# A change to a kernel

A Trainium2 kernel in raw Bass. Each change is traced through the code before it is run; then its result is given, and at the end why.

## The inputs

From the reference program:

~~~python
kernel_name = 'mk_gnn_ffn_d2_gnn_r16_ba2c1b'
~~~

The reference program's inputs, by name, type and shape:

~~~text
x: float32 [3125, 512]
src: int32 [50000]
dst: int32 [50000]
L0_gnn_Ws: float32 [8, 512, 64]
L0_gnn_Wb: float32 [8, 64]
L0_gnn_a_w: float32 [8, 128]
L0_gnn_a_b: float32 [8]
L0_ffn_Wr: float32 [512, 8]
L0_ffn_W1: float32 [8, 512, 128]
L0_ffn_b1: float32 [8, 128]
L0_ffn_W2: float32 [8, 128, 512]
L0_ffn_b2: float32 [8, 512]
L1_gnn_W_l: float32 [512, 512]
L1_gnn_W_r: float32 [512, 512]
L1_gnn_b: float32 [512]
L1_ffn_gate_w: float32 [64, 512]
L1_ffn_w1: float32 [64, 512, 256]
L1_ffn_w3: float32 [64, 512, 256]
L1_ffn_w2: float32 [64, 256, 512]
L1_ffn_sw1: float32 [512, 512]
L1_ffn_sw3: float32 [512, 512]
L1_ffn_sw2: float32 [512, 512]
~~~

## The kernel

This version passes the check below. Parts that the changes do not touch are left out, as marked.

~~~python
from contextlib import ExitStack
import numpy as np
import concourse.bass as bass
from concourse import mybir
ALU = mybir.AluOpType
ACT = mybir.ActivationFunctionType
AX = mybir.AxisListType
F32 = mybir.dt.float32
BF16 = mybir.dt.bfloat16
I32 = mybir.dt.int32
U32 = mybir.dt.uint32
ds = bass.ds
P = 128
N = 3125
D = 512
# ... lines 16 to 20 left out
H0 = 8
HD = D // H0
SUP = 2
# ... lines 24 to 28 left out
HC = HD + 1
RW = H0 * HC + 2
# ... lines 31 to 69 left out
def wait(eng, sem, value):
    if not isinstance(value, int) or value > 0:
        eng.wait_ge(sem, value)
# ... lines 73 to 91 left out
    def ps(self, name, shape, dt=F32):
        return self.ctx.enter_context(self.nc.psum_tensor(f"{self.name}_{name}", shape, dt))
# ... lines 94 to 134 left out
        ch, vv = Chain(v, self.stat, n * 2), self.nc.vector
# ... lines 136 to 140 left out
        ch, vv = Chain(v, self.inv, n), self.nc.vector
# ... lines 142 to 149 left out
def build(nc, a, out):
# ... lines 151 to 163 left out
    with ExitStack() as top:
        sb = lambda name, shape, dt=F32: top.enter_context(nc.sbuf_tensor(name, shape, dt))
        K = Shared()
        K.ident = sb("ident", [P, P])
        K.iota = sb("iota", [P, P])
        K.ones = sb("ones", [P, P])
        K.part = sb("part", [P, 1])
        K.src = sb("src_of_item", [P, NIT * SUP], I32)
        K.rel = sb("rel_of_item", [P, NIT * SUP])
        K.blk = sb("blk_of_item", [1, NIT], I32)
        K.src1 = sb("src_of_tile", [P, NIT1], I32)
        K.nrel1 = sb("negrel_of_tile", [P, NIT1])
        K.blk1 = sb("blk_of_tile", [1, NIT1], I32)
        K.rdeg = sb("rdeg", [P, NT, 1])
        K.a3 = sb("a3", [P, NT, 3, H0], BF16)
# ... lines 179 to 201 left out
def phase_first(nc, K, a, tab0, esrc, edst, reld, pend, pqd, acc):
# ... lines 203 to 208 left out
    with Phase(nc, "fi") as p:
        w = p.sb("w", [P, KT, H0 * HC + H0])
        aw = p.sb("aw", [P, H0, 2 * HD])
        prod = p.sb("prod", [P, 2, 2, H0, HD])
# ... lines 213 to 297 left out
        def _(g):
# ... lines 299 to 301 left out
            nc.gpsimd.iota(srow[:], [[1, NSUP]], base=0, channel_multiplier=0,
                           allow_small_or_imprecise_dtypes=True).then_inc(firsts, 1)
            for j in range(3):
                nc.gpsimd.iota(ip[:, j, :], [[NI2, 2]], base=j - 1, channel_multiplier=1,
                               allow_small_or_imprecise_dtypes=True).then_inc(firsts, 1)
            nc.gpsimd.memset(K.ident[:], 0.0).then_inc(idz, 1)
            nc.gpsimd.iota(srow1[:], [[1, NET]], base=0, channel_multiplier=0,
                           allow_small_or_imprecise_dtypes=True).then_inc(firsts, 1)
            nc.gpsimd.iota(ip1[:], [[NI4, LQ]], base=0, channel_multiplier=1,
                           allow_small_or_imprecise_dtypes=True).then_inc(firsts, 1)
            nc.gpsimd.iota(K.iota[:], [[1, P]], base=0, channel_multiplier=0,
                           allow_small_or_imprecise_dtypes=True).then_inc(consts, 1)
            nc.gpsimd.iota(K.part[:], [[0, 1]], base=0, channel_multiplier=1,
                           allow_small_or_imprecise_dtypes=True).then_inc(consts, 1)
            g.wait_ge(idz, 1)
            nc.gpsimd.affine_select(out=K.ident[:], in_=K.ident[:], compare_op=ALU.not_equal, fill=1.0,
# ... lines 318 to 331 left out
        def _(s):
            s.dma_start(aw[:].rearrange("p h d -> p (h d)"),
                        a["L0_gnn_a_w"].rearrange("h d -> (h d)").partition_broadcast(P)).then_inc(awl, 16)
            for kt in range(KT):
                s.dma_start(w[:, kt, 0:H0 * HC].rearrange("p (h c) -> p h c", c=HC)[:, :, 0:HD],
                            a["L0_gnn_Ws"][:, kt * P:(kt + 1) * P, :].rearrange("h p d -> p h d")).then_inc(wk[kt], 16)
            s.dma_start(wb[:, :, 0:HD], a["L0_gnn_Wb"].partition_broadcast(P)).then_inc(wl, 16)
# ... lines 339 to 361 left out
        def _(c):
            c.dma_start(flat(edst[1])[0:E], a["dst"]).then_inc(edge, 16)
            c.dma_start(flat(esrc)[0:E], a["src"]).then_inc(edge, 16)
            rows = lambda t: t.rearrange("(s e) -> s e", e=SUP * P)
            for t, lo, src in ((edst[0], 1, 0), (edst[2], 0, 1)):
                c.dma_start(rows(flat(t)[lo:lo + WHOLE]), rows(a["dst"][src:src + WHOLE])).then_inc(edge, 16)
                c.dma_start(flat(t)[lo + WHOLE:lo + WHOLE + E - src - WHOLE].unsqueeze(0),
                            a["dst"][src + WHOLE:E].unsqueeze(0)).then_inc(edge, 16)
            c.wait_ge(padr, 3)
            for t, lo, hi, v in ((esrc, E, ESLOT, 0), (edst[1], E, ESLOT, 1), (edst[0], 0, 1, 2), (edst[0], E + 1, ESLOT, 1),
                                 (edst[2], E - 1, ESLOT - 1, 1), (edst[2], ESLOT - 1, ESLOT, 2)):
                c.dma_start(flat(t)[lo:hi].unsqueeze(0), pad[:, v, 0:hi - lo]).then_inc(edge, 16)
# ... lines 374 to 381 left out
            for n in range(NT + 2):
# ... lines 383 to 391 left out
                if 0 <= m < NT:
# ... lines 393 to 397 left out
                    nc.scalar.activation(xT[:, m % 2, :], psT[m % 2][:], ACT.Copy).then_inc(copied, 1)
        @b.tensor
        def _(t):
            tens = nc.tensor
            id2 = K.ident[0:NI2, 0:NI2]
            t.wait_ge(consts, 4)
            for n in range(NT + 1):
                if n < NT:
                    t.wait_ge(normed, n + 1)
                    wait(t, copied, n - 1)
                    for kt in range(KT):
                        ins = tens.transpose(psT[n % 2][:, kt * P:(kt + 1) * P], xn[:, n % 2, kt * P:(kt + 1) * P], K.ident[:])
# ... lines 410 to 434 left out
                if n == LIST_AT + 4:
                    t.wait_ge(counted1, 2)
                    for q in range(LQ):
                        ins = tens.matmul(psY[0:1, q * NI4:(q + 1) * NI4], bcol1[:, q:q + 1], K.ident[0:NI4, 0:NI4],
                                          start=True, stop=True)
                    ins.then_inc(blocks1, 1)
                if n == LIST_AT + 9:
                    t.wait_ge(reldone1, 1)
                    t.wait_ge(blkread1, 1)
                    for q in range(LQ):
                        cols = slice(q * NI4, (q + 1) * NI4)
                        tens.transpose(psX[:, cols], df1[:, q, 0, :], K.ident[0:NI4, 0:NI4])
                        ins = tens.transpose(psY[:, cols], nr1[:, q, :], K.ident[0:NI4, 0:NI4])
# ... lines 448 to 458 left out
        def _(v):
# ... lines 460 to 465 left out
            def scores_of(kt):
                src = (w[:, kt, 0:H0 * HC].rearrange("p (h c) -> p h c", c=HC) if kt < KT else wb[:])[:, :, 0:HD]
                wc(vv.tensor_tensor(prod[:, kt % 2], src.unsqueeze(1).to_broadcast([P, 2, H0, HD]), halves, ALU.mult))
                own = w[:, kt, 0:H0 * HC].rearrange("p (h c) -> p h c", c=HC)[:, :, HD:HC] if kt < KT else wb[:, :, HD:HC]
# ... lines 470 to 483 left out
            def counts():
# ... lines 485 to 493 left out
                ch(vv.tensor_tensor(dup[:, 0], cnt[:, 0], cnt[:, 1], ALU.is_equal))
                ch(vv.tensor_tensor(dup[:, 1], cnt[:, 1], cnt[:, 2], ALU.is_equal))
# ... lines 496 to 538 left out
                ch(vv.tensor_copy(K.a3[:, lo:hi, 1, :], r_))
                ch(vv.tensor_tensor(r_, r_, K.a3[:, lo:hi, 1, :], ALU.subtract))
                ch(vv.tensor_copy(K.a3[:, lo:hi, 2, :], r_))
            def items():
                v.wait_ge(itemt, 1)
                for q in range(2):
                    ps_of = lambda t: t[:, q * SUP * NI2:(q + 1) * SUP * NI2].rearrange("p (h i) -> p i h", h=SUP)
                    to = slice(q * SUP * NI2, (q + 1) * SUP * NI2)
                    vv.tensor_copy(K.src[:, to].rearrange("p (i h) -> p i h", h=SUP), ps_of(psX))
                    ins = vv.tensor_copy(K.rel[:, to].rearrange("p (i h) -> p i h", h=SUP), ps_of(psY))
                ins.then_inc(itemsd, 1)
            def tile_list(part):
                if part == 0:
                    v.wait_ge(levels1, 1)
                    for q in range(LQ):
                        ch(vv.tensor_scalar(junk1[:], psX[0:NI4, 0:NET], ip1[:, q:q + 1], 0.0, ALU.is_lt, ALU.add,
                                            accum_out=cnt1[:, q:q + 1]))
                    vv.tensor_copy(cnti1[:], cnt1[:]).then_inc(counted1, 1)
                    vv.tensor_tensor(bcol1[:], ip1[:], cnt1[:], ALU.subtract).then_inc(counted1, 1)
                    v.wait_ge(counted1, 2)
                    ch(vv.tensor_scalar(pb1[:], bcol1[:], float(P), None, ALU.mult))
                if part == 4:
                    v.wait_ge(blocks1, 1)
                    vv.tensor_copy(K.blk1[:], psY[0:1, 0:NIT1]).then_inc(blkread1, 1)
                    v.wait_ge(got1, LQ * 2 * 16)
                    ch(vv.tensor_copy(df1[:], di1[:]))
                if part == 5:
                    for q in range(LQ):
                        ins = vv.tensor_scalar(nr1[:, q], df1[:, q, 1], -1.0, pb1[:, q:q + 1], ALU.mult, ALU.add)
                    ins.then_inc(reldone1, 1)
                if part == 9:
                    v.wait_ge(itemt1, 1)
                    vv.tensor_copy(K.src1[:], psX[:, 0:NIT1])
                    vv.tensor_copy(K.nrel1[:], psY[:, 0:NIT1])
            v.wait_ge(awl, 16)
            columns(0)
            columns(1)
            for n in range(NT + 3):
                if n == READY_AT:
                    columns(2)
                    columns(3).then_inc(wready, 1)
                    levels_of()
                    biases()
                if n == READY_AT + 1:
                    counts()
                if n < NT:
                    v.wait_ge(xl[n % FX], (n // FX) * 16 + 16)
                    ln.stats(v, n, n % 2, xt[:, n % FX, :])
                m = n - 1
                if 0 <= m < NT:
                    ln.finish(v, m, m % 2, normed)
                m = n - 3
                if 0 <= m < NT:
                    v.wait_ge(projected, m + 1)
                    wait(v, st[m % RB], 16 * (m // RB))
                    vv.tensor_tensor(row[:, m % RB, 0:H0 * HC].rearrange("p (g c) -> p g c", g=2), psS[m % 2][:, :, 0:HB],
                                     wb[:].rearrange("p (g h) c -> p g (h c)", g=2), ALU.add)
                    vv.tensor_tensor(score[:, m, :], psS[m % 2][:, 1, HB:HB + H0], cst[:], ALU.add).then_inc(kept, 1)
                if EDGE_AT <= n < EDGE_AT + 6:
                    edges(n - EDGE_AT)
                if n == EDGE_AT + 7:
                    items()
                if LIST_AT + 3 <= n <= LIST_AT + 12:
                    tile_list(n - LIST_AT - 3)
                if 1 <= n < NT:
                    vv.memset(acc[:, n - 1, :], 0.0)
                if n == NT + 2 - LATE:
                    spread_scores(0, NT - LATE)
            spread_scores(NT - LATE, NT)
            vv.memset(acc[:, NT - 1:NT, :], 0.0).then_inc(cleared, 1)
            v.wait_ge(cleared, 1)
# ... lines 610 to 623 stand in the diff
    def step_of(g, k):
        return GS[g] - 6 + k if GI[g - 1] == max(GI) else min(GS[g] - 3 + k, GS[g] - 1)
    def runs(g):
        j, out = 0, []
        while j < tiles(g):
            r = (GS[g] * SUP + j) % RING
            k = min(tiles(g) - j, RING - r)
            out.append((r, j, k))
            j += k
        return out
    with Phase(nc, "g0") as p:
        LV = 2 * H0 * TG + 2
        G = p.sb("G", [P, RING, RW])
        oh = p.sb("oh", [P, OR, SUP, P])
        ot = p.sb("ot", [P, 2, TG * P], BF16)
        pen = p.sb("pen", [P, 2, 4, P])
        pq = p.sb("pq", [1, 5, LV])
        V = p.sb("V", [1, 5, LV])
        C = p.sb("C", [1, LV])
        pqr = p.sb("pqr", [1, 2, NIT * SUP])
        z = p.sb("z", [P, TG, H0])
        zz = p.sb("zz", [P, P])
        F = p.sb("F", [P, P])
        B = p.sb("B", [P, P])
        df = p.sb("df", [P, P])
        pT = p.sb("pT", [P, P])
        mn = p.sb("mn", [1, H0])
# ... lines 651 to 664 stand in the diff
        rl = p.sem("rl")
        start = p.sem("start")
        od = p.sem("od")
        td = p.sem("td")
        tr = p.sem("tr")
        zch = p.sem("zch")
        zd = p.sem("zd")
        zt = p.sem("zt")
        fch = p.sem("fch")
        fb = p.sem("fb")
        ct = p.sem("ct")
        cch = p.sem("cch")
        cr = p.sem("cr")
        dmd = p.sem("dmd")
        fxd = p.sem("fxd")
        ci = p.sem("ci")
        mch = p.sem("mch")
        dd = p.sem("dd")
        pe = p.sem("pe")
        pt = p.sem("pt")
        pc = p.sem("pc")
        ft = p.sem("ft")
        scl = p.sem("scl")
        ready = p.sem("ready")
        scaled = p.sem("scaled")
        summed = p.sem("summed")
        added = p.sem("added")
        b = p.block(K.counted)
        vb = lambda g: 2 if g == 0 else g % 2 + (3 if GI[g] < max(GI) else 0)
        fwd = lambda T: slice(0, H0 * T)
        bwd = lambda T: slice(H0 * T + 1, 2 * H0 * T + 1)
        heads = lambda t: t.rearrange("o (h j) -> o h j", h=H0)
        PL = 16 * (H0 + 2)
        @b.sync
        def _(s):
            s.dma_start(pqr[:], pqd.rearrange("d t -> (d t)").unsqueeze(0).rearrange("o (d t) -> o d t", d=2)).then_inc(rl, 16)
            for g in range(NG):
                u, T, t0 = g % 2, tiles(g), GS[g] * SUP
                wait(s, td, g - 1)
                s.dma_start(ot[:, u, 0:T * P], reld.rearrange("i e -> (i e)")[t0 * P:(t0 + T) * P]
                            .partition_broadcast(P)).then_inc(ol[u], 16)
                wait(s, dd, g - 1)
                for h in range(H0):
                    s.dma_start(pen[h * T:(h + 1) * T, u], pend[t0:t0 + T]).then_inc(pl[u], 16)
                s.wait_ge(start, 1)
                s.dma_start(heads(pq[:, vb(g), fwd(T)])[:, :, 1:T],
                            pqd[0:1, t0:t0 + T - 1].unsqueeze(1).to_broadcast([1, H0, T - 1])).then_inc(pl[u], 16)
                s.dma_start(heads(pq[:, vb(g), bwd(T)])[:, :, 0:T - 1],
                            pqd[1:2, t0 + 1:t0 + T].unsqueeze(1).to_broadcast([1, H0, T - 1])).then_inc(pl[u], 16)
        @b.gpsimd
        def _(q):
            for g in range(NG):
                for j in range(GS[g] * SUP, GS[g + 1] * SUP):
                    wait(q, summed, (j - RING) // SUP + 1)
                    q.indirect_dma_start(G[:, j % RING, :], None, tab0,
                                         bass.IndirectOffsetOnAxis(K.src[:, j:j + 1], 0)).then_inc(gs[g % 3], 16)
        @b.tensor
        def _(t):
            tens = nc.tensor
            def targets(g, i):
                u = g % 2
# ... lines 726 to 731 stand in the diff
                    ins = tens.matmul(psD[:, j * 3 * H0:(j + 1) * 3 * H0], ot[:, u, j * P:(j + 1) * P],
                                      K.a3[:, ds(blk, 1), :, :].rearrange("p o c h -> p (o c h)"), start=True, stop=True)
                if i == GS[g + 1] - 1:
                    ins.then_inc(td, 1)
            def turn_scores(g):
                n = H0 * tiles(g)
                t.wait_ge(zd, g + 1)
                wait(t, dd, g)
                wait(t, pc, g)
                tens.transpose(psZ[0:n, :], zz[:, 0:n], K.ident[:]).then_inc(zt, 1)
# ... lines 742 to 747 stand in the diff
                T = tiles(g)
                n = H0 * T
                t.wait_ge(cr, g + 1)
                t.wait_ge(cch, 2 + 4 * g - (g == NG - 1))
                tens.transpose(psI[0:n, 0:1], C[:, fwd(T)], K.ident[0:1, 0:1])
                tens.transpose(psI[0:n, 1:2], C[:, bwd(T)], K.ident[0:1, 0:1]).then_inc(ci, 1)
# ... lines 754 to 760 stand in the diff
                wait(t, scl, g - 1)
                tens.matmul(psF, K.ones[0:1, :], K.ones[0:1, 0:H0], start=True, stop=False)
# ... lines 763 to 774 stand in the diff
                                          start=(h == 0), stop=(h == SUP - 1))
                ins.then_inc(summed, 1)
            t.wait_ge(start, 1)
            for i in range(GS[0], GS[1]):
                targets(0, i)
            turn_scores(0)
            turn_ends(0)
            turn_carries(0)
            turn_weights(0)
            for i in range(GS[1], GS[2]):
                targets(1, i)
            for n in range(NIT):
                for g in range(1, NG):
                    if n == step_of(g, 0):
                        turn_scores(g)
                    if n == step_of(g, 1):
                        turn_ends(g)
                    if n == step_of(g, 2):
                        turn_carries(g)
                    if n == min(step_of(g, 4), GS[g] - 1):
                        turn_weights(g)
                item(n)
                for g in range(2, NG):
                    k = n - max(GS[g] - LEAD, GS[g - 1] - 4)
                    if 0 <= k < GI[g] // 2:
                        targets(g, GS[g] + 2 * k)
                        targets(g, GS[g] + 2 * k + 1)
        @b.scalar
        def _(c):
            sc = nc.scalar
            def weights(g):
                T = tiles(g)
                n = H0 * T
                if g:
                    c.wait_ge(dmd, g)
                    wait(c, ft, g - 1)
                    sc.activation(fx[:], dm[:], ACT.Exp).then_inc(fxd, 1)
                c.wait_ge(dd, g + 1)
                wait(c, pt, g)
                sc.activation(pT[0:n, :], df[0:n, :], ACT.Exp).then_inc(pe, 1)
            def hand_out(g):
                n = H0 * tiles(g)
# ... lines 817 to 823 stand in the diff
                    r = (n * SUP + h) % RING
                    for hd in range(HV, H0):
                        x = G[:, r, hd * HC:hd * HC + HD]
                        ins = sc.activation(x, x, ACT.Copy, scale=G[:, r, hd * HC + HD:(hd + 1) * HC])
                ins.then_inc(scaled, 1)
            weights(0)
            hand_out(0)
            for n in range(NIT):
                for g in range(NG):
                    if g and n == min(step_of(g, 4), GS[g] - 1):
                        weights(g)
                    if g and n == min(step_of(g, 5), GS[g] - 1):
                        hand_out(g)
                    if n == GS[g]:
                        c.wait_ge(pc, g + 1)
                scale(n)
        @b.vector
        def _(v):
            vv = nc.vector
            kz, kf, kc, km = Chain(v, zch), Chain(v, fch), Chain(v, cch), Chain(v, mch)
            vv.memset(V[:], -BIG)
            vv.memset(neg[:], -1.0)
            vv.memset(pq[:], -BIG).then_inc(start, 1)
            v.wait_ge(start, 1)
            def scores(g):
# ... lines 849 to 855 stand in the diff
                v.wait_ge(gs[g % 3], 16 * sum(tiles(j) for j in range(g % 3, g + 1, 3)))
                for r, o, k in runs(g):
                    ins = vv.tensor_tensor(z[:, o:o + k, :], z[:, o:o + k, :],
                                           G[:, r:r + k, 0:H0 * HC].rearrange("p t (h c) -> p t h c", c=HC)[:, :, :, HD],
                                           ALU.add)
                kz(ins)
                wait(v, zt, g)
                vv.scalar_tensor_tensor(zz[:, 0:n].rearrange("p (h t) -> p t h", h=H0), z[:, 0:T, :], 0.2, z[:, 0:T, :],
                                        ALU.mult, ALU.max).then_inc(zd, 1)
            def scans(g):
                u, n = g % 2, H0 * tiles(g)
                v.wait_ge(pl[u], PL * (g // 2) + PL)
                v.wait_ge(zt, g + 1)
                kf(vv.tensor_tensor_scan(F[0:n, :], pen[0:n, u, 0, :], psZ[0:n, :], -BIG, ALU.add, ALU.max))
                vv.tensor_tensor_scan(B[0:n, ::-1], pen[0:n, u, 2, ::-1], F[0:n, ::-1], -BIG, ALU.add, ALU.max).then_inc(fb, 1)
            def carries(g):
                T, w_, t0 = tiles(g), vb(g), GS[g] * SUP
                n = H0 * T
# ... lines 874 to 880 stand in the diff
                                      -BIG, ALU.add, ALU.max).then_inc(cr, 1)
                v.wait_ge(cr, g + 1)
                if g == 0:
                    v.wait_ge(rl, 16)
                if g:
                    came = heads(V[:, w_, fwd(T)])[:, :, 0]
                    kc(vv.scalar_tensor_tensor(mn[:], heads(C[:, bwd(T)])[:, :, 0], pqr[:, 1, t0:t0 + 1], firsts[:, :, 0],
                                               ALU.add, ALU.max))
                    kc(vv.tensor_tensor(mn[:], mn[:], came, ALU.max))
                    wait(v, fxd, g - 1)
                    vv.tensor_tensor(dm[:], came, mn[:], ALU.subtract).then_inc(dmd, 1)
                if g + 1 < NG:
                    kc(vv.scalar_tensor_tensor(heads(V[:, vb(g + 1), fwd(tiles(g + 1))])[:, :, 0], heads(C[:, fwd(T)])[:, :, T - 1],
                                               pqr[:, 0, t0 + T - 1:t0 + T], lasts[:, :, T - 1], ALU.add, ALU.max))
            def merge(g):
                u, n = g % 2, H0 * tiles(g)
                v.wait_ge(ci, g + 1)
                km(vv.scalar_tensor_tensor(B[0:n, :], pen[0:n, u, 1, :], psI[0:n, 0:1], B[0:n, :], ALU.add, ALU.max))
                km(vv.scalar_tensor_tensor(B[0:n, :], pen[0:n, u, 3, :], psI[0:n, 1:2], B[0:n, :], ALU.add, ALU.max))
                wait(v, pe, g)
# ... lines 901 to 924 stand in the diff
                    v.wait_ge(scl, g)
                v.wait_ge(summed, n + 1)
                a1 = acc[:, ds(blk, 1), :].rearrange("p o (f c) -> p (o f) c", f=2)
                vv.tensor_tensor(a1, a1, psA[u][:, :, 0:HW], ALU.add).then_inc(added, 1)
            def turned_onehots(g):
                u, n = g % 2, tiles(g) * P
                v.wait_ge(ol[u], 16 * (g // 2) + 16)
                vv.tensor_scalar(ot[:, u, 0:n], ot[:, u, 0:n], K.part[:], None, ALU.is_equal).then_inc(od, 1)
            turned_onehots(0)
            scores(0)
            scans(0)
            turned_onehots(1)
            carries(0)
            merge(0)
            for n in range(NIT + 2):
                for g in range(1, NG):
                    if n == step_of(g, 0):
                        scores(g)
                    if n == step_of(g, 1):
                        scans(g)
                    if n == step_of(g, 2):
                        carries(g)
                    if n == step_of(g, 3):
                        merge(g)
                if n < NIT:
                    prep(n)
                for g in range(2, NG):
                    if n == max(GS[g] - LEAD, GS[g - 1] - 4):
                        turned_onehots(g)
                if n >= 2:
                    add(n - 2)
            v.wait_ge(added, NIT)
MR = 20
MO = 8
MB = 4
MT = 4
OWN_AT = NIT1 // NT
def phase_mean(nc, K, table, acc, a, own, s13, s2):
    with Phase(nc, "g1") as p:
        G = p.sb("G", [P, MR, D])
        oh = p.sb("oh", [P, MO, P])
        far = p.sb("far", [P, MT, P])
        wr = p.sb("wr", [P, KT, D])
        bb = p.sb("bb", [P, D])
        xr = p.sb("xr", [P, 2, D])
        xrT = p.sb("xrT", [P, 2, D])
        psA = [p.ps(f"psA{u}", [P, D]) for u in range(MB)]
        psU = [p.ps(f"psU{u}", [P, D]) for u in range(2)]
        psP = [p.ps(f"psP{u}", [P, D]) for u in range(2)]
        got = [p.gather_sem(f"got{q}") for q in range(MR)]
        apart = p.sem("apart")
        ready = p.sem("ready")
        summed = p.sem("summed")
        added = p.sem("added")
        zero = p.sem("zero")
        wl = p.sem("wl")
        early = p.sem("early")
        xl = [p.sem(f"xl{u}") for u in range(2)]
        turned = p.sem("turned")
        copied = p.sem("copied")
        prod = p.sem("prod")
        kept = p.sem("kept")
        b = p.block(K.counted)
        def own_tile(n, at):
            i, r = divmod(n, OWN_AT)
            return i if r == at and i < NT else None
        @b.gpsimd
        def _(g):
            for n in range(NIT1):
                wait(g, summed, n - MR + 1)
                g.indirect_dma_start(G[:, n % MR, :], None, table,
                                     bass.IndirectOffsetOnAxis(K.src1[:, n:n + 1], 0)).then_inc(got[n % MR], 16)
        @b.sync
        def _(s):
            s.dma_start(wr[:], a["L1_gnn_W_r"].rearrange("(k p) d -> p k d", p=P)).then_inc(wl, 16)
            s.dma_start(bb[:], a["L1_gnn_b"].partition_broadcast(P)).then_inc(wl, 16)
            for i in range(NT):
                wait(s, turned, i - 1)
                s.dma_start(xr[:, i % 2, :], table[i * P:(i + 1) * P, :]).then_inc(xl[i % 2], 16)
            s.dma_start(s2[:], a["L1_gnn_W_l"].rearrange("(k p) d -> p k d", p=P)).then_inc(early, 16)
            s.dma_start(s13[0:E1, 0, 0, :], a["L1_ffn_gate_w"]).then_inc(early, 16)
            s.wait_ge(early, 32)
        @b.scalar
        def _(c):
            sc = nc.scalar
            def distance(n):
                wait(c, ready, n - MT + 1)
                sc.activation(far[:, n % MT, :], K.iota[:], ACT.Abs, bias=K.nrel1[:, n:n + 1]).then_inc(apart, 1)
            def onehot(n):
                c.wait_ge(apart, n + 1)
                wait(c, summed, n - MO + 1)
                sc.activation(oh[:, n % MO, :], far[:, n % MT, :], ACT.Relu, bias=K.ones[:, 0:1],
                              scale=-1.0).then_inc(ready, 1)
            distance(0)
            for n in range(NIT1):
                if n + 1 < NIT1:
                    distance(n + 1)
                onehot(n)
                i = own_tile(n, 9)
                if i is not None:
                    c.wait_ge(turned, i + 1)
                    wait(c, prod, i - 1)
                    sc.activation(xrT[:, i % 2, :], psU[i % 2][:], ACT.Copy).then_inc(copied, 1)
        @b.tensor
        def _(t):
            tens = nc.tensor
            def item(n):
                t.wait_ge(ready, n + 1)
                t.wait_ge(got[n % MR], (n // MR) * 16 + 16)
                wait(t, added, n - MB + 1)
                for kt in range(KT):
                    cols = slice(kt * P, (kt + 1) * P)
                    ins = tens.matmul(psA[n % MB][:, cols], G[:, n % MR, cols], oh[:, n % MO, :], start=True, stop=True)
                ins.then_inc(summed, 1)
            def turn(i):
# ... lines 1040 to 1042 left out
                for kt in range(KT):
                    ins = tens.transpose(psU[u][:, kt * P:(kt + 1) * P], xr[:, u, kt * P:(kt + 1) * P], K.ident[:])
                ins.then_inc(turned, 1)
            def product(i):
# ... lines 1047 to 1049 left out
                for kt in range(KT):
                    ins = tens.matmul(psP[u][:], xrT[:, u, kt * P:(kt + 1) * P], wr[:, kt, :],
# ... lines 1052 to 1061 left out
        def _(v):
            vv = nc.vector
            vv.memset(acc[:], 0.0).then_inc(zero, 1)
            def add(n):
# ... lines 1066 to 1068 left out
                wait(v, added, n)
                v.wait_ge(summed, n + 1)
                a1 = acc[:, ds(blk, 1), :].rearrange("p o d -> p (o d)")
                vv.tensor_tensor(a1, a1, psA[n % MB][:], ALU.add).then_inc(added, 1)
            def keep(i):
                v.wait_ge(prod, i + 1)
                vv.tensor_tensor(own[:, i, :], psP[i % 2][:], bb[:], ALU.add).then_inc(kept, 1)
# ... lines 1076 to 1081 left out
            v.wait_ge(added, NIT1)
# ... lines 1083 to 1088 left out
def phase_attend(nc, K, a, acc, xmid, tab1, lg):
# ... lines 1090 to 1095 left out
    with Phase(nc, "at") as p:
# ... lines 1097 to 1111 left out
        psM = p.ps("psM", [P, D])
# ... lines 1113 to 1116 left out
        summed = p.sem("summed")
# ... lines 1118 to 1131 left out
        def _(s):
# ... lines 1133 to 1137 left out
            for n in range(NT + NB):
                if n < NT:
                    s.wait_ge(summed, n + 1)
# ... lines 1141 to 1149 left out
        def _(g):
            for n in range(NT):
                g.wait_ge(xl[n], 16)
                g.wait_ge(meaned, n + 1)
                nc.gpsimd.tensor_tensor(x1[:, n, :], x1[:, n, :], mean[:, n % TB, :], ALU.add).then_inc(summed, 1)
        @b.scalar
        def _(c):
            c.wait_ge(epsd, 1)
            def turn(n):
# ... lines 1159 to 1162 left out
                nc.scalar.activation(xnT[:, j % 2, :, o:o + P], psT[n % TP][:].rearrange("p (k t) -> p k t", k=KT),
                                     ACT.Copy).then_inc(copied, 1)
            def logits(j):
                c.wait_ge(prod, j + 1)
                wait(c, lturned, j - 1)
                nc.scalar.activation(lT[:, j % 2, 0:ATG[j] * P], psL[j % 2][0:E0, 0:ATG[j] * P],
                                     ACT.Copy).then_inc(lcopied, 1)
# ... lines 1170 to 1187 left out
        def _(t):
            t.wait_ge(wl, 16)
            def turn_back(j):
                t.wait_ge(lcopied, j + 1)
                for n in range(starts[j], ends[j]):
                    o = (n - starts[j]) * P
                    ins = nc.tensor.transpose(psM[:, n * E0:(n + 1) * E0], lT[:, j % 2, o:o + P], K.ident[0:E0, 0:E0])
# ... lines 1195 to 1204 left out
            for n in range(NT + KT + 3):
                if n < NT:
                    t.wait_ge(normed, n + 1)
                    wait(t, copied, n - TP + 1)
                    for kt in range(KT):
                        ins = nc.tensor.transpose(psT[n % TP][:, kt * P:(kt + 1) * P], xn[:, n % NB, kt * P:(kt + 1) * P],
                                                  K.ident[:])
# ... lines 1212 to 1218 left out
        def _(v):
# ... lines 1220 to 1224 left out
            d(vv.tensor_scalar(den[:], cols[:, :, :, HD], 1e-30, None, ALU.max))
            d(vv.reciprocal(den[:], den[:]))
            def mean_of(n):
                wait(v, summed, n - TB + 1)
                vv.tensor_tensor(mean[:, n % TB, :].rearrange("p (h d) -> p h d", h=H0),
                                 acc[:, n, 0:H0 * HC].rearrange("p (h c) -> p h c", c=HC)[:, :, 0:HD],
                                 den[:, n, :].unsqueeze(2).to_broadcast([P, H0, HD]), ALU.mult).then_inc(meaned, 1)
            def stats(n):
                v.wait_ge(summed, n + 1)
# ... lines 1234 to 1260 left out
            vv.tensor_copy(lg[:].rearrange("p t e -> p (t e)"), psM[:, 0:NT * E0])
# ... lines 1262 to 1284 left out
def phase_route0(nc, K, lg, tab1, a, ew):
# ... lines 1286 to 1293 left out
    with Phase(nc, "r0") as p:
# ... lines 1295 to 1335 left out
        ps = [p.ps(f"ps{u}", [P, D]) for u in range(4)]
        psC = [p.ps(f"psC{u}", [P, D]) for u in range(2)]
        g1 = p.sem("g1"); gs = p.sem("gs"); gf = p.sem("gf"); vch = p.sem("vch"); tv = p.sem("tv"); vt = p.sem("vt")
        ex = p.sem("ex"); xe = p.sem("xe"); od = p.sem("od"); os_ = p.sem("os")
        lc = p.sem("lc"); cs = p.sem("cs"); cd = p.sem("cd"); dd = p.sem("dd"); st = p.sem("st"); ws = p.sem("ws")
        b = p.block(K.counted)
        @b.gpsimd
        def _(g):
            nc.gpsimd.iota(tio[:], [[1, NT], [0, E0]], base=0, channel_multiplier=0,
# ... lines 1345 to 1356 left out
        def _(c):
# ... lines 1358 to 1360 left out
            nc.scalar.activation(ob[:, 0].rearrange("p s w -> p (s w)"), obm[:].rearrange("p s w -> p (s w)"), ACT.Copy,
                                 scale=K.part[:]).then_inc(os_, 1)
        @b.tensor
        def _(t):
# ... lines 1365 to 1367 left out
            tens.transpose(ps[0][0:E0, 0:P], m8[:], K.ident[:]).then_inc(vt, 1)
# ... lines 1369 to 1373 left out
            tens.transpose(ps[3][:, 0:P], vf[:, 0:P], K.ident[:])
            tens.transpose(ps[3][0:HI, P:2 * P], vf[:, P:W], K.ident[:]).then_inc(vt, 1)
            def count(n, k, u):
                t.wait_ge(cs, n + 1)
                tens.matmul(psC[u][:, 0:NC], same[:], cnt[:], start=True, stop=True).then_inc(cd, 1)
# ... lines 1379 to 1389 left out
            tens.transpose(ps[2][:, 0:P], rk[:, 0, :], K.ident[:])
            tens.transpose(ps[2][:, P:W], rk[0:HI, 1, :], K.ident[0:HI, 0:HI]).then_inc(vt, 1)
# ... lines 1392 to 1398 left out
            t.wait_ge(dd, 1)
# ... lines 1400 to 1402 left out
        def _(v):
# ... lines 1404 to 1406 left out
            bc = lambda t: t.unsqueeze(1).to_broadcast([P, NT, E0])
            ch(vv.tensor_reduce(pv[:], K.ident[:, 0:TAIL], AX.X, ALU.add))
# ... lines 1409 to 1413 left out
            ch(vv.tensor_reduce(e8[:], K.ident[:].rearrange("p (a e) -> p e a", e=E0), AX.X, ALU.add))
            v.wait_ge(vt, 1)
            ch(vv.tensor_reduce(m1[:], ps[0][0:E0, 0:P], AX.X, ALU.max))
            vv.tensor_scalar(dg[:], K.ident[0:E0, 0:E0], m1[:], None, ALU.mult).then_inc(tv, 1)
            vv.tensor_copy(same[:].rearrange("p (a e) -> p a e", e=E0),
                           e8[:].unsqueeze(1).to_broadcast([P, S, E0])).then_inc(gs, 1)
# ... lines 1420 to 1422 left out
            vv.tensor_copy(nth[:], K.iota[:, 1:S + 1])
# ... lines 1424 to 1434 left out
            vv.tensor_reduce(e16[:], K.ident[:].rearrange("p (e a) -> p e a", a=S), AX.X, ALU.add)
            vv.tensor_reduce(half[:], K.ident[:].rearrange("p (e c a) -> p e c a", c=2, a=S // 2), AX.X, ALU.add)
            vv.tensor_reduce(low[:], K.ident[:].rearrange("p (e a) -> p a e", a=S // 2), AX.X, ALU.add)
# ... lines 1438 to 1442 left out
            def step(n, k, u):
                c = Chain(v, lc, n * 3)
                c(vv.tensor_tensor(cand[:], thr[:].bitcast(I32).to_broadcast([P, NC]), inc_[:], ALU.bitwise_or))
# ... lines 1446 to 1451 left out
                c(vv.scalar_tensor_tensor(msk[:], psC[u][:, 0:NC], CAP0 - 0.5, cand[:].bitcast(F32), ALU.is_gt, ALU.mult))
# ... lines 1453 to 1455 left out
            ch(vv.tensor_scalar(hit[:].rearrange("p h n -> p (h n)"), values, thr[:], None, ALU.is_equal))
# ... lines 1457 to 1476 left out
            for c in range(S):
                ins = vv.tensor_scalar(obm[:, c, :], rb[:, 0, :], float(c), None, ALU.is_equal)
            ins.then_inc(od, 1)
            vv.tensor_tensor(oa[:], rb[:, 1, :].unsqueeze(2).to_broadcast([P, W, S]),
                             nth[:].unsqueeze(1).to_broadcast([P, W, S]), ALU.is_equal)
            v.wait_ge(g1, 1)
            v.wait_ge(od, 1)
            vv.tensor_tensor(ob[:, 1], obm[:], tio[:].rearrange("p t e -> p (t e)").unsqueeze(1).to_broadcast([P, S, W]),
                             ALU.mult).then_inc(tv, 1)
            v.wait_ge(vt, 8)
            ch(vv.tensor_tensor(own[:], ps[3][:, 0:2 * S * E0].rearrange("p (w e) -> p w e", e=E0),
                                e16[:].unsqueeze(1).to_broadcast([P, 2 * S, E0]), ALU.mult))
            ch(vv.tensor_reduce(idf[:], own[:], AX.X, ALU.add))
            ch(vv.scalar_tensor_tensor(idf[:, 0:S], idf[:, S:2 * S], float(P), idf[:, 0:S], ALU.mult, ALU.add))
            vv.tensor_tensor(apart[:], idf[:, 0:S].unsqueeze(1).to_broadcast([P, S // 2, S]),
                             low[:].unsqueeze(2).to_broadcast([P, S // 2, S]), ALU.mult).then_inc(dd, 1)
            v.wait_ge(vt, 9)
            vv.tensor_copy(ew.ix[:], ps[0][:, 0:2 * E0])
def phase_experts0(nc, K, a, tab1, xmid, ew, acc, tab2):
    HC = CAP0 // P
# ... lines 1497 to 1499 left out
    with Phase(nc, "e0") as p:
# ... lines 1501 to 1542 left out
        def _(t):
            tens = nc.tensor
            for e in range(E0):
                u = e % 2
                t.wait_ge(got[e], 16 * HC)
                for c in range(HC):
                    wait(t, cop, 2 * e - 1 + c)
                    for kt in range(KT):
                        ins = tens.transpose(psT[2 * u + c][:, kt * P:(kt + 1) * P],
                                             g[:, e * HC + c, kt * P:(kt + 1) * P], K.ident[:])
# ... lines 1553 to 1565 left out
        def _(c_):
            for e in range(E0):
                u = e % 2
                for c in range(HC):
                    c_.wait_ge(turned, HC * e + c + 1)
                    wait(c_, hd, e - 1)
                    nc.scalar.activation(xT[:, u, :, c * P:(c + 1) * P],
                                         psT[2 * u + c][:].rearrange("p (k t) -> p k t", k=KT), ACT.Copy).then_inc(cop, 1)
# ... lines 1574 to 1576 left out
                for c in range(HC):
                    c_.wait_ge(yb, HC * e + c + 1)
                    j = e * HC + c
                    nc.scalar.activation(y[:, u, c, :], y[:, u, c, :], ACT.Copy,
# ... lines 1581 to 1609 left out
def phase_sage(nc, K, a, acc, own, xmid, tab3, ys, s13, s2, top, tix):
# ... lines 1611 to 1625 left out
    with Phase(nc, "sg") as p:
# ... lines 1627 to 1697 left out
        def _(c):
            c.wait_ge(gt, 1)
            nc.scalar.activation(gT[:], psG[0][:, 0:KT * E1].rearrange("p (k e) -> p k e", k=KT), ACT.Copy).then_inc(gc, 1)
            c.wait_ge(ready, 1)
            for n in range(STEPS + 1):
# ... lines 1703 to 1707 left out
                for i in gates.get(n, ()):
                    c.wait_ge(tn, i + 1)
                    nc.scalar.activation(own[:, i, :], psN[i % 2][:], ACT.Copy).then_inc(cn, 1)
# ... lines 1711 to 1721 left out
        def _(t):
            tens = nc.tensor
            for kt in range(KT):
                ins = tens.transpose(psG[0][:, kt * E1:(kt + 1) * E1], gw[:, kt * P:(kt + 1) * P], K.ident[0:E1, 0:E1])
# ... lines 1726 to 1734 left out
            for n in range(STEPS):
# ... lines 1736 to 1741 left out
                for i in gates.get(n, ()):
                    t.wait_ge(nd, i + 1)
                    wait(t, cn, i - 1)
                    for kt in range(KT):
                        ins = tens.transpose(psN[i % 2][:, kt * P:(kt + 1) * P], xn[:, i % NB, kt * P:(kt + 1) * P],
                                             K.ident[:])
# ... lines 1748 to 1802 left out
def phase_moe(nc, K, a, xmid, tab3, xsh, ys, xnT, s13, s2, top, tix, out):
# ... lines 1804 to 1812 left out
    with Phase(nc, "mo") as p:
# ... lines 1814 to 1824 left out
        psA, psB, psY, psR = bank[0:2], bank[2:4], bank[4:6], bank[6:8]
        eX, eH, eY = psA, psB, psR
        with ExitStack() as r1:
            rb = lambda name, shape, dt=F32: r1.enter_context(nc.sbuf_tensor(f"mo_{name}", shape, dt))
# ... lines 1829 to 1831 left out
            oh = rb("oh", [P, TOP, NT, E1], BF16)
# ... lines 1833 to 1977 left out
        def _(q_):
            nc.gpsimd.affine_select(out=tri[:], in_=K.ones[:], compare_op=ALU.is_gt, fill=0.0, base=0,
                                    pattern=[[1, P]], channel_multiplier=-1).then_inc(g1, 1)
            nc.gpsimd.iota(tio[:], [[1, NT], [0, TOP]], base=0, channel_multiplier=0,
# ... lines 1982 to 2001 left out
        def shared_up(t, j, f):
            tiles = groups[j]
            c, w_ = j * KT + f, len(tiles) * P
            wait(t, shd, c - 1)
            for o, i in ((psA, 0), (psB, 1)):
                for kt in range(KT):
                    ins = nc.tensor.matmul(o[c % 2][:, 0:w_], s13[:, i, kt, f * P:(f + 1) * P],
                                           xnT[:, tiles[0]:tiles[-1] + 1, kt * P:(kt + 1) * P],
# ... lines 2010 to 2023 left out
        def _(t):
# ... lines 2025 to 2033 left out
            def overs():
                t.wait_ge(oqd, 1)
                tens.matmul(psR[1][0:1, 0:P], oq[:], K.ident[:], start=True, stop=True).then_inc(ovd, 1)
# ... lines 2037 to 2042 left out
            def turn():
                t.wait_ge(idd, 1)
                tens.transpose(psR[1][:, 0:NI1], idf[:], K.ident[0:NI1, 0:NI1]).then_inc(idt, 1)
# ... lines 2046 to 2056 left out
            def step(n, k, q):
                u = q % 2
                if n_ok(n, q, 0):
                    t.wait_ge(got[q], k * 16 + 16)
                    wait(t, cop, n - 1)
                    for kt in range(KT):
                        ins = tens.transpose(eX[u][:, kt * P:(kt + 1) * P], g[:, q, kt * P:(kt + 1) * P], K.ident[:])
# ... lines 2064 to 2092 left out
        def _(c_):
            def shared_act(c):
# ... lines 2095 to 2097 left out
                nc.scalar.activation(ssg[:, c % 2, 0:w_], psA[c % 2][:, 0:w_], ACT.Sigmoid).then_inc(ssd, 1)
# ... lines 2099 to 2101 left out
            def step(n, k, q):
                if n_ok(n, q, 0):
# ... lines 2104 to 2106 left out
                    nc.scalar.activation(xT[:, u], eX[u][:].rearrange("p (k t) -> p k t", k=KT), ACT.Copy).then_inc(cop, 1)
# ... lines 2108 to 2120 left out
            nc.scalar.activation(fin[:], K.part[0:1, :], ACT.Copy).then_inc(allst, 1)
# ... lines 2122 to 2124 left out
        def _(v):
# ... lines 2126 to 2128 left out
            def shared_mul(c):
# ... lines 2130 to 2132 left out
                sc_(vv.tensor_tensor(ssg[:, c % 2, 0:w_], ssg[:, c % 2, 0:w_], psA[c % 2][:, 0:w_], ALU.mult))
# ... lines 2134 to 2146 left out
            ch(vv.tensor_reduce(pv[:], K.ident[:, 0:TAIL], AX.X, ALU.add))
            ch(vv.tensor_scalar(oq[:], pv[:], -1000.0, 1000.0, ALU.mult, ALU.add))
            ch(vv.tensor_scalar(exf[:, NT - 1, :], exf[:, NT - 1, :], oq[:], None, ALU.add))
            io = K.iota[:, 0:E1].unsqueeze(1).to_broadcast([P, NT, E1])
            for k in range(TOP):
                ins = vv.tensor_tensor(oh[:, k], io, exf[:, :, k:k + 1].to_broadcast([P, NT, E1]), ALU.is_equal)
            ch(ins)
            vv.tensor_tensor(both[:], oh[:, 0], oh[:, 1], ALU.add).then_inc(bothd, 1)
# ... lines 2155 to 2158 left out
            ch(vv.tensor_tensor(ok[:], top[:, :, 0:TOP], den[:].to_broadcast([P, NT, TOP]), ALU.mult))
# ... lines 2160 to 2191 left out
            def position(k):
                ch(vv.tensor_tensor(prd[:], oh[:, k], within[:], ALU.mult))
                ch(vv.tensor_reduce(pos[:, :, k], prd[:], AX.X, ALU.add))
                ch(vv.tensor_tensor(prd[:], oh[:, k], ovx[:].unsqueeze(1).to_broadcast([P, NT, E1]), ALU.mult))
# ... lines 2196 to 2226 left out
            spread = lambda t, r, w_: t[:, r * PB:(r + 1) * PB].unsqueeze(2).to_broadcast([P, PB, w_])
            def onehots(r):
                wait(v, om, r)
                vv.tensor_tensor(oa[:], K.iota[:, 0:NI1].unsqueeze(1).to_broadcast([P, PB, NI1]), spread(fi, r, NI1),
                                 ALU.is_equal)
                ch(vv.tensor_tensor(ob[:, :, 0, :], K.iota[:].unsqueeze(1).to_broadcast([P, PB, P]), spread(lo, r, P),
                                    ALU.is_equal))
# ... lines 2234 to 2320 left out
~~~

## The check

Each version is built for the chip and then run in the instruction-level simulator with its race detector on. The run must end, and the outputs must be finite and agree with the reference within bounds. A version can fail by a data race, a semaphore race, a deadlock, NaN or inf, wrong values, a read of memory that it has not written, or a refusal by the build. The simulator fills memory that was never written with NaN and refuses most reads of bytes that still belong to an earlier tile.

## Change 1, to the kernel above

~~~diff
--- before.py
+++ after.py
@@ -610,14 +610,15 @@
 GI = (4,) + (8,) * 26 + (4, 4)
 GS = tuple(sum(GI[:j]) for j in range(len(GI) + 1))
 RING = 40
-OR = 4
-HA = 3
+OR = 6
+GB = 3
+HA = 4
 def phase_gat(nc, K, tab0, reld, pend, pqd, acc):
     NG = len(GI)
     TG = max(GI) * SUP
     HV = H0 - HA
     HW = RW // 2
-    LEAD = max(GI) + 4
+    LEAD = max(GI) + 2
     assert GS[-1] == NIT and RING % SUP == 0 and TG * H0 == P
     def tiles(g):
         return GI[g] * SUP
@@ -651,14 +652,14 @@
         dm = p.sb("dm", [1, H0])
         fx = p.sb("fx", [1, H0])
         neg = p.sb("neg", [1, H0])
-        psA = [p.ps(f"psA{u}", [P, 2, D]) for u in range(2)]
+        psA = [p.ps(f"psA{u}", [P, 2, D]) for u in range(GB)]
         psD = p.ps("psD", [P, D])
         psM = p.ps("psM", [P, D])
-        psP = [p.ps(f"psP{u}", [P, D]) for u in range(2)]
-        psZ = psM[:, 0:P]
-        psI = psM[:, P:P + 2]
-        psC = psM[:, P + 8:3 * P + 10]
-        psF = psD[:, 3 * P + 8:3 * P + 8 + H0]
+        psZ = psD[:, 3 * P:4 * P]
+        psP = psM[:, 0:P]
+        psC = psM[:, P:3 * P]
+        psI = psM[:, 3 * P:3 * P + 2]
+        psF = psM[:, 3 * P + 8:3 * P + 8 + H0]
         gs = [p.gather_sem(f"gs{j}") for j in range(3)]
         ol = [p.sem(f"ol{u}") for u in range(2)]
         pl = [p.sem(f"pl{u}") for u in range(2)]
@@ -726,6 +727,7 @@
                 if i == GS[g]:
                     t.wait_ge(od, g + 1)
                     wait(t, tr, g)
+                    wait(t, dd, g)
                 blk = t.value_load(K.blk[0:1, i:i + 1], min_val=0, max_val=NT - 1)
                 for h in range(SUP):
                     j = (i - GS[g]) * SUP + h
@@ -742,6 +744,7 @@
             def turn_ends(g):
                 n = H0 * tiles(g)
                 t.wait_ge(fb, g + 1)
+                wait(t, scl, g - 1)
                 tens.transpose(psC[0:1, 0:n], F[0:n, P - 1:P], K.ident[0:n, 0:n])
                 tens.transpose(psC[0:1, P:P + n], B[0:n, 0:1], K.ident[0:n, 0:n]).then_inc(ct, 1)
             def turn_carries(g):
@@ -754,7 +757,8 @@
             def turn_weights(g):
                 n = H0 * tiles(g)
                 t.wait_ge(pe, g + 1)
-                tens.transpose(psP[g % 2][:, 0:n], pT[0:n, :], K.ident[0:n, 0:n]).then_inc(pt, 1)
+                wait(t, pc, g)
+                tens.transpose(psP[:, 0:n], pT[0:n, :], K.ident[0:n, 0:n]).then_inc(pt, 1)
             def factors(g):
                 n = GS[g]
                 t.wait_ge(fxd, g)
@@ -763,12 +767,12 @@
                 tens.matmul(psF, oh[0:1, n % OR, 0, :], fx[:], start=False, stop=False)
                 tens.matmul(psF, oh[0:1, n % OR, 0, :], neg[:], start=False, stop=True).then_inc(ft, 1)
             def item(n):
-                u, r = n % 2, n * SUP % RING
+                u, r = n % GB, n * SUP % RING
                 t.wait_ge(ready, n + 1)
                 if n and n in GS:
                     factors(GS.index(n))
                 t.wait_ge(scaled, n + 1)
-                wait(t, added, n - 1)
+                wait(t, added, n - GB + 1)
                 for f in range(2):
                     for h in range(SUP):
                         ins = tens.matmul(psA[u][:, f, 0:HW], oh[:, n % OR, h, :], G[:, r + h, f * HW:(f + 1) * HW],
@@ -817,7 +821,7 @@
                 c.wait_ge(pt, g + 1)
                 for r, o, k in runs(g):
                     ins = sc.activation(G[:, r:r + k, 0:H0 * HC].rearrange("p t (h c) -> p t h c", c=HC)[:, :, :, HD],
-                                        psP[g % 2][:, 0:n].rearrange("p (h t) -> p t h", h=H0)[:, o:o + k, :], ACT.Copy)
+                                        psP[:, 0:n].rearrange("p (h t) -> p t h", h=H0)[:, o:o + k, :], ACT.Copy)
                 ins.then_inc(pc, 1)
             def scale(n):
                 for h in range(SUP):
@@ -849,7 +853,6 @@
                 T = tiles(g)
                 n = H0 * T
                 v.wait_ge(td, g + 1)
-                wait(v, ft, g - 1)
                 vv.tensor_reduce(z[:, 0:T, :], psD[:, 0:T * 3 * H0].rearrange("p (t c h) -> p t h c", c=3, h=H0),
                                  AX.X, ALU.add).then_inc(tr, 1)
                 v.wait_ge(tr, g + 1)
@@ -874,7 +877,7 @@
                 firsts, lasts = (psC[0:1, d * P:d * P + n].rearrange("o (h t) -> o h t", h=H0) for d in (1, 0))
                 v.wait_ge(ct, g + 1)
                 kc(vv.tensor_copy(V[:, w_, 1:1 + 2 * n].rearrange("o (d h t) -> o d h t", d=2, h=H0)[:, :, :, 0:T - 1],
-                                  psC[0:1, 0:2 * (P + 1)].rearrange("o (d x) -> o d x", d=2)[:, :, 0:n]
+                                  psC[0:1, 0:2 * P].rearrange("o (d x) -> o d x", d=2)[:, :, 0:n]
                                   .rearrange("o d (h t) -> o d h t", h=H0)[:, :, :, 0:T - 1]))
                 vv.tensor_tensor_scan(C[:, fwd(T)], pq[:, w_, fwd(T)], V[:, w_, fwd(T)], -BIG, ALU.add, ALU.max)
                 vv.tensor_tensor_scan(C[:, bwd(T)][:, ::-1], pq[:, w_, bwd(T)][:, ::-1], V[:, w_, bwd(T)][:, ::-1],
@@ -901,24 +904,22 @@
                 vv.tensor_tensor(df[0:n, :], psZ[0:n, :], B[0:n, :], ALU.subtract).then_inc(dd, 1)
             def prep(n):
                 r = n * SUP % RING
-                wait(v, summed, n - OR + 1)
-                vv.tensor_tensor(oh[:, n % OR], K.iota[:].unsqueeze(1).to_broadcast([P, SUP, P]),
-                                 K.rel[:, n * SUP:(n + 1) * SUP].unsqueeze(2).to_broadcast([P, SUP, P]), ALU.is_equal)
+                if n % 2 == 0:
+                    wait(v, summed, n - OR + 2)
+                    vv.tensor_tensor(oh[:, n % OR:n % OR + 2].rearrange("p i h t -> p (i h) t"),
+                                     K.iota[:].unsqueeze(1).to_broadcast([P, 2 * SUP, P]),
+                                     K.rel[:, n * SUP:(n + 2) * SUP].unsqueeze(2).to_broadcast([P, 2 * SUP, P]), ALU.is_equal)
                 if n in GS:
                     v.wait_ge(pc, GS.index(n) + 1)
-                g = next(g for g in range(NG) if GS[g] <= n < GS[g + 1])
-                j = (n - GS[g]) * SUP
-                w = psP[g % 2][:, 0:H0 * tiles(g)].rearrange("p (h t) -> p t h", h=H0)[:, j:j + SUP, 0:HV]
-                x = G[:, r:r + SUP, 0:HV * HC].rearrange("p t (h c) -> p t h c", c=HC)[:, :, :, 0:HD]
+                rows = G[:, r:r + SUP, 0:HV * HC].rearrange("p t (h c) -> p t h c", c=HC)
+                x, w = rows[:, :, :, 0:HD], rows[:, :, :, HD]
                 vv.tensor_tensor(x, x, w.unsqueeze(3).to_broadcast([P, SUP, HV, HD]), ALU.mult).then_inc(ready, 1)
             def add(n):
-                u = n % 2
+                u = n % GB
                 blk = v.value_load(K.blk[0:1, n:n + 1], min_val=0, max_val=NT - 1)
                 wait(v, added, n)
                 if n and n in GS:
                     g = GS.index(n)
-                    if g + 1 < NG:
-                        v.wait_ge(td, g + 2)
                     x = acc[:, ds(blk, 1), 0:H0 * HC].rearrange("p o (h c) -> p (o h) c", c=HC)
                     v.wait_ge(ft, g)
                     vv.tensor_tensor(x, x, psF.unsqueeze(2).to_broadcast([P, H0, HC]), ALU.mult).then_inc(scl, 1)
~~~

### Trace

1. The hunks in order.
   - Constants: `OR` 4 to 6, new `GB = 3`, `HA` 3 to 4 (so `HV` 5 to 4), `LEAD` 12 to 10.
   - PSUM: three `psA` pairs, no `psP` banks. `psZ` moves to `psD` columns 384:512. `psP`, `psC`, `psI` and `psF` share `psM`.
   - `targets`: new `wait(t, dd, g)` at a group's first item.
   - `turn_ends`: new `wait(t, scl, g - 1)`.
   - `turn_weights`: new `wait(t, pc, g)`, single `psP`.
   - `item`: `psA` slot `n % GB`, wait `added >= n - 2`.
   - `hand_out`: reads the single `psP`.
   - `scores`: the `ft` wait goes.
   - `carries`: `psC` view is `0:2 * P`.
   - `prep`: two items' one-hots at each even n; the weight is read from G.
   - `add`: slot `n % GB`; the `td` wait goes.

2. PSUM space. `psA` is [128, 2, 512] fp32, two banks each, so three take 6 banks; `psD` and `psM` take one each. The sum is 8 banks, which is what the Trainium skill's PSUM page gives per partition. Columns in `psD`: targets use T*3*H0 = 16*24 = 384, then `psZ` 384:512. In `psM`: `psP` 0:128, `psC` 128:384, `psI` 384:386, `psF` 392:400. Nothing overlaps.

3. `psC` halves. `turn_ends` writes at 0 and at `P`; `firsts`, `lasts` use `d * P`; the copy's view splits 256 columns into two of 128. These agree in where the halves start.

4. One-hots. `GI` sums to 4 + 208 + 8 = 220, so `GS` = 0, 4, 12, 20, ... and NIT = 220. Pairs at n = 0, 2, 4 fill slots 0:2, 2:4, 4:6; n = 6 returns to slot 0 and waits `summed >= 6 - 6 + 2 = 2`, so items 0 and 1 are done. The last pair, n = 218, uses slots 218 % 6 = 2 and 3 and rel columns 436:440 of 440. `factors` reads slot `n % OR` in the tensor queue before item n's `summed`, so the reuse wait covers it too.

5. Weight from G. Who writes column `HD` of each head before `prep` reads it? `hand_out(g)` writes it on ScalarE and increments `pc`; `prep` at `n in GS` waits `pc >= g + 1`, with 0 in `GS`. For n = 0 this is `pc >= 1`. The head split is 0:4 on VectorE and 4:8 on ScalarE, so the scaled columns are disjoint. This closes.

6. `psA` rotation. Item 3 reuses slot 0 and waits `added >= 1`, which `add(0)` raises. VectorE runs `add(n - 2)` after `prep(n)`, so item n needs `added >= n - 2` while `prep(n)` precedes `add(n - 2)`. Item 3 needs `ready >= 4` from `prep(3)` and `add(0)` from trip 2. No cycle comes from here.

7. `psD` now carries `psZ`, which VectorE reads in `scans` and `merge`, while `targets` of the next group write the same bank. The new `wait(t, dd, g)` asks that `merge(g - 1)` be done before `targets(g)` begin. Does every such wait fall behind what `merge(g - 1)` needs from TensorE? `merge(g)` starts with `v.wait_ge(ci, g + 1)`, and `ci` is raised only by `turn_carries(g)`, on the same tensor queue as `targets`. So `turn_carries(g - 1)` must be issued before `targets(g, GS[g])`.

8. Middle trip, g = 4: GS[3] = 20, GS[4] = 28. The first target comes at n = max(28 - 10, 20 - 4) = 18. `turn_carries(3)` comes at `step_of(3, 2)` = 20 - 6 + 2 = 16, and `merge(3)` on VectorE at 17. The order holds.

9. First trips. g = 1: `targets(1, 4)` stand before the loop and wait `dd >= 1`; `merge(0)` stands before VectorE's loop and `turn_carries(0)` before these targets. That works.
   g = 2: first target at n = max(GS[2] - LEAD, GS[1] - 4) = max(12 - 10, 0) = 2, with k = 0 and i = 12 = GS[2], so the `if i == GS[g]` branch is taken and the wait is `dd >= 2`, that is, `merge(1)`.
   For g = 1, `GI[0]` is 4, not `max(GI)`, so `step_of(1, k)` = min(4 - 3 + k, 3): scores 1, ends 2, carries 3, merge 3.
   So `turn_carries(1)` stands in tensor trip n = 3, after `targets(2, 12)` and `targets(2, 13)` of trip 2.

10. Is the trip order in the tensor loop as supposed? The body runs the `turn_*` calls, then `item(n)`, then the `targets` loop. Trip 2 gives `turn_ends(1)`, `item(2)`, `targets(2, 12)`. The queue stops there at `dd >= 2`. `dd` is incremented only by `merge`'s last line, once per group. After `merge(0)` it is 1. VectorE in trip 3 runs `carries(1)`, which `turn_ends(1)` satisfies through `ct`, then `merge(1)`, which waits `ci >= 2`. `ci` is 1, and the increment to 2 lies behind the blocked wait. Pulling loads ahead does not help: the Trainium skill's TensorE page lets only LDWEIGHTS move ahead and keeps matmuls in program order, and a transpose is a matmul.

11. Could something earlier release it? The other waits of `targets(2, 12)` are `od >= 3`, from `turned_onehots(2)` in VectorE's trip 2, and `tr >= 2`, from `scores(1)` in trip 1; both arrive. ScalarE's `weights(1)` waits `dd >= 2` as well and stops at trip 3. The DMA queues raise neither `dd` nor `ci`. The cycle is TensorE on `dd`, VectorE on `ci`.

12. Removed waits, briefly. The `ft` wait in `scores` and the `td` wait in `add` guarded `psF` inside `psD`; `psF` is now in `psM`, where `turn_ends` waits `scl >= g - 1`. Before trip 3 no `factors` call has run, since the first is at item 4, so none of this is met. Earlier uses of `psM` are chained: `turn_carries(0)` follows `cr` and `cch`, `turn_weights(0)` follows `pe` after `dd`, and `turn_scores(1)` waits `pc >= 1` before `turn_ends(1)` writes the bank.

13. Weighing. Operands and spaces look legal and the early accesses are ordered. The circular wait of steps 9 and 10 depends on no timing: it arises on every schedule at tensor trip 2, before the first group change. The forecast is a hang in the second phase's opening items, with outputs never produced.

Verdict before the run: it deadlocks (chance of passing: 3 in 100).

### Result

The version deadlocked.

~~~text
DeadlockException: Deadlock detected!
simulate(): machine quiescent with 7 timeline(s) still parked — deadlock:
  Core 0: DVE waits for PE, PE waits for DVE.
  The program has branches, so an instruction said to be still to come may never run.
  Core 0: DVE is stuck at I-11642 (TensorScalarPtr, kernel.py:901): g0_ci (Sem176) is 1 and must be >= 2. PE I-3883 (Matmult, kernel.py:756) would add 1, but comes 14 instructions after I-3847, where PE is stuck; 27 more instructions would add to it.
  Core 0: PE is stuck at I-3847 (TensorLoad, kernel.py:731): g0_dd (Sem178) is 1 and must be >= 2. DVE I-11647 (TensorTensor, kernel.py:904) would add 1, but comes 3 instructions after I-11642, where DVE is stuck; 27 more instructions would add to it.
  Core 0: SP is stuck at I-1513 (DMACopy, kernel.py:709): g0_dd (Sem178) is 1 and must be >= 2. DVE I-11647 (TensorTensor, kernel.py:904) would add 1, but comes 3 instructions after I-11642, where DVE is stuck; 27 more instructions would add to it.
  Core 0: PL is stuck at I-2022 (RegisterMove, just before kernel.py:720): g0_summed (Sem186) is 3 and must be >= 4. PE I-3893 (Matmult, kernel.py:778) would add 1, but comes 21 instructions after I-3847, where PE is stuck; 216 more instructions would add to it.
  Core 0: ACT is stuck at I-9564 (EventSemaphore, just before kernel.py:818): g0_dd (Sem178) is 1 and must be >= 2. DVE I-11647 (TensorTensor, kernel.py:904) would add 1, but comes 3 instructions after I-11642, where DVE is stuck; 27 more instructions would add to it.
~~~

## Trying a fix

Steps 9 and 10 of the trace found this fault. PE's `g0_dd` line is `targets(2, 12)`, stuck at 1 of 2; DVE's `g0_ci` line is `merge(1)`, also 1 of 2. The SP, ACT and PL lines follow. `turn_carries(1)` must move to trip 2, ahead of those targets.

~~~diff
--- before.py
+++ after.py
@@ -624,5 +624,5 @@
         return GI[g] * SUP
     def step_of(g, k):
-        return GS[g] - 6 + k if GI[g - 1] == max(GI) else min(GS[g] - 3 + k, GS[g] - 1)
+        return GS[g] - 6 + k if GI[g - 1] == max(GI) else min(GS[g] - (4 if g == 1 else 3) + k, GS[g] - 1)
     def runs(g):
         j, out = 0, []
~~~

Group 1 now takes trips 0, 1, 2, 3, so `turn_carries(1)` precedes `targets(2, 12)`, which still end at trip 5 before `scores(2)`. Group 28 keeps its steps: one trip earlier, `carries(28)` would precede the `add(212)` that `turn_ends(28)` needs. Its first targets, at 208, follow `turn_carries(27)`. No storage changes. The risk is a race in the shared `psM` and `psD`, hidden until now; the waits on `pc`, `dd` and `scl` seem to cover it. Chance of passing: 87 in 100.

The patched version passed the check.

The pass confirms that `turn_carries(1)` in trip 2 breaks the cycle; the patched version was not run on a chip. It cures the fault and keeps all of change 1. The price is that `scores(1)` now stands before `prep(0)`. "must move to trip 2" is too strong: starting the targets in trip 3 also puts them behind `turn_carries(1)`. That start alone would not do, though: at two items a trip the last targets of group 2 would stand in trip 6 behind `turn_scores(2)`, which needs `scores(2)`, which waits for them through `td`. They would also have to end by trip 5, or the steps of group 2 would have to move. The start rule in both loops still ignores `step_of`.

## Why change 1 failed

The rule is that a wait on an in-order queue may not stand in front of the instruction that its increment depends on. It comes from the code's waits. Before the change `psZ` lay in `psM`, and `targets` had no `dd` wait. A chip would hang too: the Trainium skill's TensorE page keeps matmuls in program order, so the awaited transpose, which is a matmul, cannot pass the blocked wait.

The trace in hindsight. Steps 9 and 10 decided it, and they hold, as do the middle-trip figures of step 8 (start 18, carries 16, merge 17). The result bears out step 11 on ACT, and `g0_summed` at 3 shows items 0 to 2 finished. The PSUM layout, the paired one-hots, the three `psA` slots and the weight read from G stay unchanged in the patched version, so the check raised nothing against them.

To carry over. When a wait is added to work issued early on an in-order queue, compute for every group, the first and the short ones included, whether the increment depends on an instruction placed later on that same queue, since a start rule that suits full groups may not suit the others.
